# A change to a kernel

A Trainium2 kernel in Tile for eight cores. Each change is traced through the code before it is run; then its result is given, and at the end why.

## The inputs

From the reference program:

~~~python
kernel_name = 'mk_conv_seq_d2_conv_nhwc768_r4_cd877f'
~~~

The reference program's inputs, by name, type and shape, before any split over the cores:

~~~text
x: bfloat16 [8, 16, 16, 192]
L0_conv_qkv_w: bfloat16 [192, 576]
L0_conv_qkv_b: bfloat16 [576]
L0_conv_proj_w: bfloat16 [192, 192]
L0_conv_proj_b: bfloat16 [192]
L0_conv_rel_pos_h: bfloat16 [27, 16]
L0_conv_rel_pos_w: bfloat16 [27, 16]
L0_conv_norm1_w: bfloat16 [192]
L0_conv_norm1_b: bfloat16 [192]
L0_conv_norm2_w: bfloat16 [192]
L0_conv_norm2_b: bfloat16 [192]
L0_conv_fc1_w: bfloat16 [192, 768]
L0_conv_fc1_b: bfloat16 [768]
L0_conv_fc2_w: bfloat16 [768, 192]
L0_conv_fc2_b: bfloat16 [192]
L1_conv_wq: bfloat16 [192, 576]
L1_conv_bq: bfloat16 [576]
L1_conv_wk: bfloat16 [192, 576]
L1_conv_bk: bfloat16 [576]
L1_conv_wv: bfloat16 [192, 576]
L1_conv_bv: bfloat16 [576]
L1_conv_rel_pos_0: bfloat16 [31, 48]
L1_conv_rel_pos_1: bfloat16 [31, 48]
L1_conv_wo: bfloat16 [576, 192]
L1_conv_bo: bfloat16 [192]
L1_conv_ln1_scale: bfloat16 [192]
L1_conv_ln1_offset: bfloat16 [192]
L1_conv_ln2_scale: bfloat16 [192]
L1_conv_ln2_offset: bfloat16 [192]
L1_conv_w1: bfloat16 [192, 768]
L1_conv_b1: bfloat16 [768]
L1_conv_w2: bfloat16 [768, 192]
L1_conv_b2: bfloat16 [192]
~~~

## The kernel

This version passes the check below.

~~~python
import numpy as np
import ml_dtypes
from concourse import mybir
from concourse.kernels.custom_comms.operand import get_peer_info
from concourse.libnrt import PhysicalAddress, logical_to_physical_core_id
BF = mybir.dt.bfloat16
F32 = mybir.dt.float32
AX = mybir.AxisListType
ALU = mybir.AluOpType
ACT = mybir.ActivationFunctionType
def input_shard_spec():
    return {"x": (("core_a", "core_b", "hbm"), None, None, None)}
def _key_orders():
    grid = [(a, b) for a in range(14) for b in range(14)]
    common = [(a, b) for a in range(2, 14) for b in range(2, 14)][:98]
    cset = set(common)
    real = [
        None,
        [(a, b) for a in range(14) for b in range(2)],
        [(a, b) for a in range(2) for b in range(14)],
        [(a, b) for a in range(2) for b in range(2)],
    ]
    orders = [grid]
    for w in (1, 2, 3):
        rs = set(real[w])
        rest = [k for k in grid if k not in rs and k not in cset]
        orders.append(real[w] + rest + common)
    for o in orders:
        assert len(o) == 196 and len(set(o)) == 196
    return orders
def _consts():
    orders = _key_orders()
    parts = {}
    parts["ident"] = np.eye(128)
    wq = [(r * 16 + c) for r in range(14) for c in range(14)]
    win = wq + [r * 16 + c for r in range(14) for c in (14, 15)]
    win += [r * 16 + c for r in (14, 15) for c in range(14)] + [r * 16 + c for r in (14, 15) for c in (14, 15)]
    assert sorted(win) == list(range(256))
    e0 = np.zeros((32, 4, 196))
    for w in range(4):
        for n, (a, b) in enumerate(orders[w]):
            e0[a, w, n] = 1
            e0[16 + b, w, n] = 1
            e0[31, w, n] = 1
    parts["e0"] = np.tile(e0.reshape(32, -1), (4, 1))
    na = np.zeros((128, 112))
    nb = np.zeros((128, 112))
    ncw = np.zeros((128, 3, 32))
    for n, t in enumerate(win):
        if n < 112:
            na[t, n] = -1
        elif n < 196:
            nb[t - 128, n - 112] = -1
        elif n < 224:
            nb[96 + n - 196, n - 112] = -1
        else:
            for g in range(3):
                ncw[32 * g + n - 224, g, n - 224] = -1
    parts["na"], parts["nb"], parts["nc"] = na, nb, ncw.reshape(128, -1)
    perm = np.zeros((128, 5, 256))
    for n, t in enumerate(win):
        if n < 128:
            perm[n, 0, t] = 1
        else:
            w = 0 if n < 196 else 1 if n < 224 else 2 if n < 252 else 3
            perm[n - 128, 1 + w, t] = 1
    for s, (lo, hi) in enumerate(PERM_RANGES):
        assert perm[:, s, :lo].sum() == 0 and perm[:, s, hi:].sum() == 0
        parts["perm%d" % s] = perm[:, s, lo:hi]
    parts["nident"] = -np.eye(128)
    e1 = np.zeros((32, 256))
    for a in range(16):
        for b in range(16):
            e1[a, a * 16 + b] = 1
            if b < 15:
                e1[16 + b, a * 16 + b] = 1
    e1[31] = 1
    e1v = np.zeros((128, 2, 256))
    for e in range(2):
        for v in range(2):
            e1v[64 * e + 32 * v : 64 * e + 32 * v + 32, v] = e1
    parts["e1"] = e1v.reshape(128, -1)
    offs, o = {}, 0
    for k, v in parts.items():
        offs[k] = (o, v.shape[1])
        o += v.shape[1]
    arr = np.concatenate(list(parts.values()), axis=1).astype(ml_dtypes.bfloat16)
    sel0 = np.zeros((31, 14, 14))
    for hq in range(14):
        for j in range(14):
            sel0[hq - j + 13, hq, j] = 1
    sel1h = np.zeros((31, 16, 32))
    sel1w = np.zeros((31, 16, 32))
    for hq in range(16):
        for j in range(16):
            sel1h[hq - j + 15, hq, j] += 1
            sel1w[hq, hq, j] += 1
            if j < 15:
                sel1w[hq - j + 15, hq, 16 + j] += 1
                sel1w[hq, hq, 16 + j] -= 1
    sel = np.concatenate([sel0.reshape(31, -1), sel1h.reshape(31, -1), sel1w.reshape(31, -1)], axis=1).astype(ml_dtypes.bfloat16)
    return arr, offs, sel
PERM_RANGES = ((0, 146), (146, 222), (14, 224), (224, 254), (238, 256))
WINS = ((0, 14, 0, 14, 0, 196), (0, 14, 14, 16, 196, 28), (14, 16, 0, 14, 224, 28), (14, 16, 14, 16, 252, 4))
def kernel(tc, ins, outs):
    nc = tc.nc
    x_in, out = ins["x"], outs[0]
    carr, coffs, sel_np = _consts()
    cdram = nc.inline_tensor(carr, name="kconsts")
    sdram = nc.inline_tensor(sel_np, name="ksel")
    from contextlib import ExitStack
    with ExitStack() as es:
        cp = es.enter_context(tc.tile_pool(name="cp", bufs=1))
        wk = es.enter_context(tc.tile_pool(name="wk", bufs=1))
        pt = es.enter_context(tc.tile_pool(name="pt", bufs=8))
        ps = es.enter_context(tc.psum_pool(name="ps", bufs=8))
        mine = wk.tile([128, 2, 192], BF, name="mine")
        with tc.manual_schedule():
            _body(tc, nc, ins, x_in, cdram, coffs, sdram, sel_np.shape[1], cp, wk, pt, ps, mine)
        every = wk.tile([128, 8, 384], BF, name="every")
        minef = mine[:].rearrange("p t c -> p (t c)")
        ob = out[:, :, :, :].rearrange("b h w c -> b (h w c)").rearrange("b (p x) -> p b x", p=128)
        def route(src, dst):
            info = get_peer_info(src, dst)
            return dict(pid=info.peer_pid, routing_id=info.peer_routing_id, dma_engine_mask=info.peer_dma_mask)
        with tc.collective(replica_groups=[list(range(8))], shared_outs=[every[:]], sems=1) as cc:
            (recv,) = cc.sems
            for arm in tc.SwitchCoreId([mybir.EngineType.Pool, mybir.EngineType.SP], n=256):
                rank = arm.logical % 8
                chip = [_address(arm, arm.logical - rank + r) for r in range(8)]
                assert chip[rank].phys == arm.pa.phys
                if rank:
                    cc.remote_dma(every[:, rank, :], minef, remote_sem=recv, **route(arm.pa, chip[0]))
                else:
                    cc.wait_entry_barrier(synchronizes=[every[:]])
                    nc.sync.dma_start(out=ob[:, 0, :], in_=minef)
                    n = sum(bin(route(chip[r], chip[0])["dma_engine_mask"]).count("1") for r in range(1, 8))
                    cc.wait_inc(recv, n, acquire=[every[:]])
                    nc.sync.dma_start(out=ob[:, 1:8, :], in_=every[:, 1:8, :])
def _address(arm, logical):
    phys = logical_to_physical_core_id(logical, arm.node_id_4)
    return PhysicalAddress.from_phys(phys, arm.pa.node_id)
def _body(tc, nc, ins, x_in, cdram, coffs, sdram, nsel, cp, wk, pt, ps, mine):
    V, A, P, T, S = nc.vector, nc.scalar, nc.gpsimd, nc.tensor, nc.sync
    def bank():
        return ps.tile([128, 512], F32, name="s")
    def mm(o, lhsT, rhs, start=False, stop=False):
        T.matmul(o, lhsT=lhsT, rhs=rhs, start=start, stop=stop, skip_group_check=True)
    ncon = max(o + n for o, n in coffs.values())
    ct = cp.tile([128, ncon], BF, name="ct")
    def C(k):
        o, n = coffs[k]
        return ct[:, o : o + n]
    def load_c(first, last):
        lo, hi = coffs[first][0], coffs[last][0] + coffs[last][1]
        S.dma_start(out=ct[:, lo:hi], in_=cdram[:, lo:hi])
    x_sb = wk.tile([128, 2, 192], BF, name="x_sb")
    xf = x_in[:, :, :, :].rearrange("b h w c -> (b h w) c")
    S.dma_start(out=x_sb[:], in_=xf.rearrange("(p t) c -> p t c", p=128))
    A.preload_act_table_set("natural_log_exp_and_others")
    lnv = cp.tile([96, 16], BF, name="lnv")
    lnf = cp.tile([96, 16], F32, name="lnf")
    def load_vec2(i, name, eng):
        eng.dma_start(out=lnv[:, 2 * i : 2 * i + 2], in_=ins[name][:].rearrange("(c p) -> p c", p=96))
    load_vec2(0, "L0_conv_norm1_w", P)
    load_vec2(1, "L0_conv_norm1_b", P)
    load_c("ident", "ident")
    r0 = cp.tile([31, 2, 16], BF, name="r0")
    r1 = cp.tile([31, 2, 48], BF, name="r1")
    selt = cp.tile([31, nsel], BF, name="selt")
    S.dma_start(out=r0[0:27, 0, :], in_=ins["L0_conv_rel_pos_h"][:, :])
    S.dma_start(out=r0[0:27, 1, :], in_=ins["L0_conv_rel_pos_w"][:, :])
    S.dma_start(out=selt[0:27, 0:196], in_=sdram[0:27, 0:196])
    def load_k(t, w, b=None):
        if b is not None:
            S.dma_start(out=t[96:97, 0, :], in_=ins[b][:].unsqueeze(0))
        S.dma_start(out=t[0:96, :, :], in_=ins[w][:, :].rearrange("(k p) c -> p k c", p=96))
    wqkv = cp.tile([97, 2, 576], BF, name="wqkv")
    load_k(wqkv, "L0_conv_qkv_w", "L0_conv_qkv_b")
    load_c("e0", "nc")
    load_c("perm0", "perm4")
    wproj = cp.tile([65, 3, 192], BF, name="wproj")
    S.dma_start(out=wproj[0:64, :, :], in_=ins["L0_conv_proj_w"][:, :].rearrange("(g p) c -> p g c", p=64))
    S.dma_start(out=wproj[64:65, 0, :], in_=ins["L0_conv_proj_b"][:].unsqueeze(0))
    for i, nm in enumerate(("L0_conv_norm2_w", "L0_conv_norm2_b", "L1_conv_ln1_scale", "L1_conv_ln1_offset", "L1_conv_ln2_scale", "L1_conv_ln2_offset")):
        load_vec2(2 + i, nm, S)
    def load_mlp(w1, b1, w2, b2, tag):
        t1 = cp.tile([97, 2, 768], BF, name=tag + "w1")
        load_k(t1, w1, b1)
        t2 = cp.tile([128, 6, 192], BF, name=tag + "w2")
        S.dma_start(out=t2[:], in_=ins[w2][:, :].rearrange("(k p) c -> p k c", p=128))
        tb = cp.tile([128, 192], BF, name=tag + "b2")
        S.dma_start(out=tb[:], in_=ins[b2][:].unsqueeze(0).to_broadcast([128, 192]))
        return t1, t2, tb
    mlp0 = load_mlp("L0_conv_fc1_w", "L0_conv_fc1_b", "L0_conv_fc2_w", "L0_conv_fc2_b", "m0")
    for j, nm in enumerate(("L1_conv_rel_pos_0", "L1_conv_rel_pos_1")):
        S.dma_start(out=r1[:, j, :], in_=ins[nm][:, :])
    S.dma_start(out=selt[:, 196:], in_=sdram[:, 196:])
    wl1 = []
    for n in "qkv":
        t = cp.tile([97, 2, 592], BF, name="wl1" + n)
        S.dma_start(out=t[96:97, 0, 0:576], in_=ins["L1_conv_b" + n][:].unsqueeze(0))
        S.dma_start(out=t[0:96, :, 0:576], in_=ins["L1_conv_w" + n][:, :].rearrange("(k p) c -> p k c", p=96))
        wl1.append(t)
    load_c("nident", "e1")
    wo = [cp.tile([97, 192], BF, name="woA"), cp.tile([96, 5, 192], BF, name="woB")]
    S.dma_start(out=wo[0][0:96, :], in_=ins["L1_conv_wo"][0:96, :])
    S.dma_start(out=wo[1][:], in_=ins["L1_conv_wo"][96:576, :].rearrange("(k p) c -> p k c", p=96))
    S.dma_start(out=wo[0][96:97, :], in_=ins["L1_conv_bo"][:].unsqueeze(0))
    mlp1 = load_mlp("L1_conv_w1", "L1_conv_b1", "L1_conv_w2", "L1_conv_b2", "m1")
    def zero(eng, ap):
        eng.memset(ap.bitcast(F32), 0.0)
    zt = cp.tile([128, 256], BF, name="zt")
    zero(V, zt[:])
    eps = cp.tile([128, 1], F32, name="eps")
    V.memset(eps[:], 1e-5)
    e96 = cp.tile([97, 1], BF, name="e96")
    V.memset(e96[:], 0.0)
    V.memset(e96[96:97, :], 1.0)
    BDJ = 14 * 128 + 16
    bd0 = cp.tile([128, 2 * BDJ], BF, name="bd0")
    zero(V, bd0[:, 0:BDJ])
    xn = [cp.tile([97, 2, 256], BF, name=f"xn{i}") for i in range(4)]
    P.memset(xn[0][96:97, 0, :], 1.0)
    zero(P, bd0[:, BDJ : 2 * BDJ])
    q1z = wk.tile([128, 3, 128], BF, name="q1z")
    rw1 = wk.tile([128, 3, 128], BF, name="rw1")
    on0 = [wk.tile([128, 6, 64], BF, name=f"on0_{g}") for g in range(3)]
    qz = wk.tile([128, 3, 2, 32], BF, name="qz")
    rz = wk.tile([128, 3, 2, 32], BF, name="rz")
    mxW = cp.tile([128, 7, 128], BF, name="mxW")
    zero(P, mxW[:].rearrange("p a b -> p (a b)"))
    vv = cp.tile([98, 2, 12, 4, 17], BF, name="vv")
    for z in (q1z, rw1):
        zero(P, z[:].rearrange("p g n -> p (g n)"))
    zero(P, qz[:].rearrange("p g k n -> p (g k n)"))
    zero(P, rz[:].rearrange("p g k n -> p (g k n)"))
    P.memset(vv[:, :, :, :, 16], 1.0)
    vl1 = cp.tile([128, 2, 12, 49], BF, name="vl1")
    bd1 = [cp.tile([128, 16, 160], BF, name="bd1h"), cp.tile([128, 16, 160], BF, name="bd1w")]
    oT0 = [cp.tile([65, 256], BF, name=f"oT0{g}") for g in range(3)]
    oTA = cp.tile([97, 256], BF, name="oTA")
    held = [bank()]
    def R(t):
        return held[0][:, 192 * t : 192 * t + 192]
    def alt(ap, t):
        return ap.rearrange("p (n t) -> p t n", t=2)[:, t, :]
    def warm(slot, into=None):
        n = FILL[slot]
        if n:
            b = into if into is not None else bank()
            for _ in range(n):
                mm(b[:, 0:256], zt[:, 0:128], zt[:], start=True, stop=True)
    def layernorm(src, li, idx, after=None, mid=None):
        w, bvec = lnf[:, 4 * li : 4 * li + 2], lnf[:, 4 * li + 2 : 4 * li + 4]
        st = wk.tile([128, 2, 6], F32, name=f"st{idx}")
        mv = wk.tile([128, 2, 2], F32, name=f"mv{idx}")
        rs = wk.tile([128, 2], F32, name=f"rs{idx}")
        xh = [wk.tile([128, 192], BF, name=f"xh{idx}_{t}") for t in range(2)]
        for t in range(2):
            V.bn_stats(st[:, t, :], src(t))
            V.bn_aggr(mv[:, t, :], st[:, t, :])
            A.activation(rs[:, t : t + 1], mv[:, t, 1:2], ACT.Ln, bias=eps[:])
            A.activation(rs[:, t : t + 1], rs[:, t : t + 1], ACT.Exp, scale=-0.5)
        if after is not None:
            A.preload_act_table(after)
        warm(f'ln{idx}a', held[0] if idx == 0 else None)
        b = [bank(), bank()]
        for t in range(2):
            V.tensor_scalar(xh[t][:], src(t), mv[:, t, 0:1], rs[:, t : t + 1], op0=ALU.subtract, op1=ALU.mult)
            for c in range(2):
                if idx == 0 and t == 1 and c == 0:
                    warm('ln0t', held[0])
                mm(alt(b[c][0:96, 0:256], t), xh[t][:, 96 * c : 96 * c + 96], C("ident"), start=True, stop=True)
        if mid:
            mid()
        V.tensor_scalar(xn[idx][0:96, 0, :], b[0][0:96, 0:256], w[:, 0:1], bvec[:, 0:1], op0=ALU.mult, op1=ALU.add)
        A.activation(xn[idx][0:96, 1, :], b[1][0:96, 0:256], ACT.Identity, bias=bvec[:, 1:2], scale=w[:, 1:2])
        warm(f'ln{idx}b', held[0] if idx == 0 else None)
    def xs(idx, ck, sl=slice(0, 256)):
        return xn[idx][0 : 97 - ck, ck, sl]
    def wsl(t, ck, sl):
        return t[0 : 97 - ck, ck, sl]
    def mlp(idx, m, func, tag, after_gelu):
        w1, w2, b2 = m
        hT = wk.tile([128, 6, 256], BF, name=tag + "hT")
        for t in range(2):
            mm(R(t), C("ident"), b2[:])
        for j in range(3):
            b = bank()
            for u in range(2):
                k = 2 * j + u
                for ck in range(2):
                    mm(b[:, 256 * u : 256 * u + 256], wsl(w1, ck, slice(128 * k, 128 * k + 128)), xs(idx, ck), start=(ck == 0), stop=(ck == 1))
            A.activation(hT[:, 2 * j : 2 * j + 2, :], b[:].rearrange("p (u t) -> p u t", u=2), func)
        after_gelu()
        warm(f'ge{idx}')
        for k in range(6):
            for t in range(2):
                mm(R(t), alt(hT[:, k, :], t), w2[:, k, :], stop=(k == 5))
    def grid(ap):
        return ap.rearrange("p (r c) -> p r c", c=16)
    def grid3(ap):
        return ap.rearrange("p g (r c) -> p g r c", c=16)
    bt = [bank(), bank()]
    def bd_mm():
        for j in range(2):
            for i in range(4):
                mm(bt[i // 2][32 * i : 32 * i + 16, 256 * j : 256 * j + 196], r0[0:27, j, :], selt[0:27, 0:196], start=True, stop=True)
    def bd_evac(eng, i):
        eng(
            bd0[32 * i : 32 * i + 16, :].rearrange("p (j x) -> p j x", j=2)[:, :, 0 : 14 * 128].rearrange("p j (a b) -> p j a b", b=128)[:, :, :, 32 * i : 32 * i + 14],
            bt[i // 2][32 * i : 32 * i + 16, :].rearrange("p (j x) -> p j x", j=2)[:, :, 0:196].rearrange("p j (a b) -> p j a b", b=14),
        )
    def ln0_mid():
        bd_mm()
        V.tensor_copy(lnf[:, 0:4], lnv[:, 0:4])
    layernorm(lambda t: x_sb[:, t, :], 0, 0, mid=ln0_mid)
    b = bank()
    for h in range(12):
        i, g = h % 4, h // 4
        mm(b[32 * i : 32 * i + 32, g : g + 1], wqkv[0:97, 0, 192 + 16 * h : 192 + 16 * h + 32], e96[:], start=True, stop=True)
    bks = wk.tile([128, 3], F32, name="bks")
    kT = wk.tile([128, 3, 784], BF, name="kT")
    for i in range(2):
        bd_evac(A.copy, i)
        bd_evac(V.tensor_copy, 2 + i)
    V.tensor_scalar(bks[:], b[:, 0:3], 0.25, None, op0=ALU.mult)
    xw = cp.tile([97, 2, 352], BF, name="xw")
    def x_win(w):
        ra, rb, ca, cb, f0, m = WINS[w]
        P.tensor_copy(xw[0:96, :, f0 : f0 + m].rearrange("p k (r c) -> p k r c", c=cb - ca), grid3(xn[0][0:96])[:, :, ra:rb, ca:cb])
    def k_pads(i):
        lo, hi = ((224, 392), (420, 588), (592, 784))[i]
        P.tensor_copy(kT[:, :, lo:hi], bks[:].unsqueeze(2).to_broadcast([128, 3, hi - lo]))
    P.memset(xw[96:97, 0, :], 1.0)
    P.memset(xw[0:96, :, 256:352], 0.0)
    x_win(0)
    k_pads(0)
    qT = wk.tile([128, 3, 256], BF, name="qT")
    qW = wk.tile([128, 3, 60], BF, name="qW")
    def proj4(b, u, s, g):
        for ck in range(2):
            for i in range(4):
                c0 = 192 * s + 16 * (4 * g + i)
                mm(b[32 * i : 32 * i + 32, 256 * u : 256 * u + 256], wsl(wqkv, ck, slice(c0, c0 + 32)), xs(0, ck), start=(ck == 0), stop=(ck == 1))
    bq = [bank(), bank()]
    proj4(bq[0], 0, 0, 0)
    proj4(bq[0], 1, 0, 1)
    proj4(bq[1], 0, 0, 2)
    bk = [bank(), bank()]
    proj4(bk[0], 0, 1, 0)
    proj4(bk[0], 1, 1, 1)
    proj4(bk[1], 0, 1, 2)
    A.copy(qT[:, 0:2, :], bq[0][:].rearrange("p (u t) -> p u t", u=2))
    V.tensor_copy(qT[:, 2, :], bq[1][:, 0:256])
    def q_win(w):
        ra, rb, ca, cb, f0, m = WINS[w]
        P.tensor_copy(qW[:, :, f0 - 196 : f0 - 196 + m].rearrange("p g (r c) -> p g r c", c=cb - ca), grid3(qT[:])[:, :, ra:rb, ca:cb])
    P.tensor_copy(q1z[:, :, 96:128].rearrange("p g (r c) -> p g r c", c=2), grid3(qT[:])[:, :, :, 14:16])
    for w in (1, 2, 3):
        q_win(w)
    k_pads(1)
    k_pads(2)
    for w in (1, 2, 3):
        x_win(w)
    def k_evac(eng, w, bb, g0, n):
        ra, rb, ca, cb, f0, m = WINS[w]
        if True:
            sg = grid3(bb[:, 0 : 256 * n].rearrange("p (u t) -> p u t", u=n))
            for u in range(n if w == 0 else 1):
                us = slice(u, u + 1) if w == 0 else slice(0, n)
                dst = kT[:, g0 + us.start : g0 + us.stop, 196 * w : 196 * w + m].rearrange("p u (r c) -> p u r c", c=cb - ca)
                if eng is A:
                    A.mul(dst, sg[:, us, ra:rb, ca:cb], 0.25)
                else:
                    V.tensor_scalar(dst, sg[:, us, ra:rb, ca:cb], 0.25, None, op0=ALU.mult)
    for w in (0, 2, 3, 1):
        k_evac(A, w, bk[0], 0, 2)
        k_evac(V, w, bk[1], 2, 1)
    warm('qk', held[0])
    relS = wk.tile([128, 3, 256], BF, name="relS")
    for u in range(2):
        rp = bank()
        rp4 = rp[:, 0:384].rearrange("p (g t) -> p g t", g=3)
        for r in range(8):
            row = 8 * u + r
            hq = row if row < 14 else row - 14
            mm(rp4[:, :, 16 * r : 16 * r + 16], bd0[:, 128 * hq : 128 * hq + 128], qT[:, :, 16 * row : 16 * row + 16], start=(r == 0))
        for c in range(16):
            wq_ = c if c < 14 else c - 14
            mm(
                grid3(rp4)[:, :, :, c], bd0[:, 1792 + 128 * wq_ : 1792 + 128 * wq_ + 128],
                grid3(qT[:])[:, :, 8 * u : 8 * u + 8, c], stop=(c == 15),
            )
        (A.copy if u else V.tensor_copy)(relS[:, :, 128 * u : 128 * u + 128], rp4)
    V.tensor_copy(rw1[:, :, 96:128].rearrange("p g (r c) -> p g r c", c=2), grid3(relS[:])[:, :, :, 14:16])
    E0 = C("e0")
    def quad(mk_out, g, lq, w, qk, start=False):
        for i in range(4):
            if qk:
                r = slice(32 * i, 32 * i + 16)
                mm(mk_out(i), lq(r), kT[r, g, 196 * w : 196 * w + 196], start=start)
            else:
                r = slice(32 * i, 32 * i + 32)
                mm(mk_out(i), lq(r), E0[r, 196 * w : 196 * w + 196], stop=True)
    def nm_col(i):
        return slice(32 * i + 31, 32 * i + 32)
    def scores0(g):
        bs = [bank() for _ in range(4)]
        quad(lambda i: bs[i][:, 0:196], g, lambda r: qT[r, g, 0:128], 0, True, True)
        quad(lambda i: bs[i][0:96, 196:392], g, lambda r: qT[r, g, 128:224], 0, True)
        quad(lambda i: bs[i][:, 196:392], g, lambda r: q1z[r, g, :], 1, True)
        quad(lambda i: bs[i][:, 0:196], g, lambda r: relS[r, g, 0:128], 0, False)
        quad(lambda i: bs[i][0:96, 196:392], g, lambda r: relS[r, g, 128:224], 0, False)
        quad(lambda i: bs[i][:, 196:392], g, lambda r: rw1[r, g, :], 1, False)
        return bs
    def max0(g, bs):
        for i in range(4):
            V.tensor_reduce(mxW[:, 2 * g : 2 * g + 2, nm_col(i)], bs[i][:, 0:392].rearrange("p (s k) -> p s k", s=2), axis=AX.X, op=ALU.max)
    def win23(eng, dst, src_):
        for k, (ca, cb, n0) in enumerate(((0, 14, 0), (14, 16, 28))):
            eng(dst[:, :, k, n0 : n0 + 2 * (cb - ca)].rearrange("p g (r c) -> p g r c", r=2), grid3(src_[:])[:, :, 14:16, ca:cb])
    win23(P.tensor_copy, qz, qT)
    win23(P.tensor_copy, rz, relS)
    warm('rel', held[0])
    bs0 = scores0(0)
    max0(0, bs0)
    bvm, bvp = bank(), bank()
    def vmm(o, w, a, n, start):
        for ck in range(2):
            f0 = WINS[w][4] + a
            mm(o[0:n, :], xw[0 : 97 - ck, ck, f0 : f0 + n], wsl(wqkv, ck, slice(384, 576)), start=(start and ck == 0), stop=(ck == 1))
    for kt in range(2):
        vmm(bvm[:, 192 * kt : 192 * kt + 192], 0, 98 * kt, 98, kt == 0)
    mm(bvp[0:98, 0:192], e96[:].to_broadcast([97, 98]), wqkv[0:97, 0, 384:576], start=True, stop=True)
    vmm(bvp[:, 192:384], 3, 0, 98, False)
    A.copy(vv[:, :, :, 0, 0:16], bvm[0:98, 0:384].rearrange("p (k h d) -> p k h d", k=2, d=16))
    vsrc = bvp[0:98, 0:192].rearrange("p (h d) -> p h d", d=16)
    for kt in range(2):
        A.copy(vv[:, kt, :, 1:4, 0:16], vsrc.unsqueeze(2).to_broadcast([98, 12, 3, 16]))
    A.copy(vv[0:4, 0, :, 3, 0:16], bvp[0:4, 192:384].rearrange("p (h d) -> p h d", d=16))
    warm('c', held[0])
    bsc = [bank(), bank(), bank(), bank()]
    for qk in (True, False):
        src_ = qz if qk else rz
        for k in range(2):
            for g in range(3):
                quad(lambda i: bsc[i][32 * g : 32 * g + 32, 0:196], g, lambda r: src_[r, g, k, :], 2 + k, qk, k == 0)
    for i in range(4):
        V.tensor_reduce(mxW[0:96, 6, nm_col(i)], bsc[i][0:96, 0:196], axis=AX.X, op=ALU.max)
    warm('sc1', held[0])
    max0(1, scores0(1))
    def nb0_mm(g):
        nb = held[0]
        for n, (ra, rb, ca, cb, f0, m) in enumerate(WINS):
            mm(nb[:, f0 : f0 + m].rearrange("p (r c) -> p r c", c=cb - ca), C("ident"), grid3(relS[:])[:, g, ra:rb, ca:cb], start=(n == 0))
        mm(nb[:, 0:112], mxW[:, 2 * g, :], C("na"))
        mm(nb[:, 112:224], mxW[:, 2 * g + 1, :], C("nb"))
        mm(nb[:, 224:256], mxW[:, 6, :], C("nc")[:, 32 * g : 32 * g + 32], stop=True)
        relN = wk.tile([128, 256], BF, name=f"relN{g}")
        return nb, relN
    PIECES = [(0, 98 * kt, 256 * kt, 0, 196) for kt in range(2)]
    PIECES += [(w, 0, WINS[w][4], WINS[w][4], WINS[w][5]) for w in (1, 2, 3)] + [(1, 98, 256 + 196, 196, 60)]
    def st0(g, relN):
        hb = [bank() for _ in range(4)]
        for n, (w, k0, o0, f0, m) in enumerate(PIECES):
            ks = slice(196 * w + k0, 196 * w + k0 + 98)
            for i, b in enumerate(hb):
                r = slice(32 * i, 32 * i + 16)
                q = grid(qT[r, g, :])[:, 0:14, 0:14] if f0 == 0 else qW[r, g, f0 - 196 : f0 - 196 + m]
                mm(b[0:98, o0 : o0 + m], kT[r, g, ks], q, start=(n == 0))
        for (w, k0, o0, f0, m) in PIECES:
            ks = slice(196 * w + k0, 196 * w + k0 + 98)
            for i, b in enumerate(hb):
                r = slice(32 * i, 32 * i + 32)
                mm(b[0:98, o0 : o0 + m], E0[r, ks], relN[r, f0 : f0 + m], stop=True)
        return hb
    def ex0(b):
        p = pt.tile([98, 512], BF, name="p")
        A.activation(p[:], b[0:98, :], ACT.Exp)
        return p
    def pv0(g, ob, i, p):
        h = 4 * g + i
        for kt in range(2):
            mm(ob[:, 17 * i : 17 * i + 17], p[:, 256 * kt : 256 * kt + 128], vv[:, kt, h, 0, :], start=(kt == 0), stop=(kt == 1))
        for kt in range(2):
            mm(ob[:, 68 + 68 * i : 136 + 68 * i], p[:, 256 * kt + 128 : 256 * kt + 256], vv[:, kt, h, :, :].rearrange("p w d -> p (w d)"), start=(kt == 0), stop=(kt == 1))
    def norm0(g, ob):
        ov = ob[:, 0:340].rearrange("p (s d) -> p s d", d=17)
        rc = wk.tile([128, 20], F32, name=f"rc{g}")
        on = on0[g]
        V.reciprocal(rc[:], ov[:, :, 16])
        V.tensor_tensor(
            on[:, 0, :].rearrange("p (i d) -> p i d", d=16), ov[:, 0:4, 0:16], rc[:, 0:4].unsqueeze(2).to_broadcast([128, 4, 16]), op=ALU.mult,
        )
        V.tensor_tensor(
            on[:, 1:5, :].rearrange("p w (i d) -> p i w d", d=16),
            ov[:, 4:20, 0:16].rearrange("p (i w) d -> p i w d", w=4),
            rc[:, 4:20].rearrange("p (i w) -> p i w", w=4).unsqueeze(3).to_broadcast([128, 4, 4, 16]),
            op=ALU.mult,
        )
        return on
    def perm0(on):
        b = bank()
        for s, (lo, hi) in enumerate(PERM_RANGES):
            mm(b[:, lo:hi], on[:, s : s + 2, :].rearrange("p a b -> p (a b)"), C("perm%d" % s), start=(s == 0), stop=(s == 4))
        return b
    late = []
    def statics(n):
        for _ in range(n):
            if late:
                late.pop(0)()
    late.append(lambda: P.memset(oT0[0][64:65, :], 1.0))
    for g in range(3):
        late.append(lambda g=g: P.memset(on0[g][:, 5, :], 0.0))
    for g in (1, 2):
        late.append(lambda g=g: P.memset(oT0[g][64:65, :], 0.0))
        late.append(lambda g=g: P.memset(wproj[64:65, g, :], 0.0))
    for t_ in xn[1:]:
        late.append(lambda t_=t_: P.memset(t_[96:97, 0, :], 1.0))
    late.append(lambda: P.tensor_copy(lnf[:, 4:16], lnv[:, 4:16]))
    late.append(lambda: P.memset(oTA[96:97, :], 1.0))
    late.append(lambda: P.memset(vl1[:, :, :, 48], 1.0))
    for t_ in bd1:
        late.append(lambda t_=t_: zero(P, t_[:].rearrange("p a b -> p (a b)")))
    for t_ in wl1[0:2]:
        late.append(lambda t_=t_: P.memset(t_[:, :, 576:592], 0.0))
    statics(99)
    def rel_evac(nbr, eng=V.tensor_copy):
        eng(nbr[1][:], nbr[0][:, 0:256])
        return nbr[1]
    def oT_evac(g, bp):
        A.copy(oT0[g][0:64, :], bp[0:64, 0:256])
    def v_small():
        bvw = bank()
        for w in (1, 2):
            vmm(bvw[:, 192 * (w - 1) : 192 * w], w, 0, 98, w == 1)
        A.copy(vv[0:28, 0, :, 1:3, 0:16].rearrange("p h w d -> p w h d"), bvw[0:28, 0:384].rearrange("p (w h d) -> p w h d", w=2, d=16))
    def pv0_all(g, pl):
        ob = bank()
        for i in range(4):
            pv0(g, ob, i, pl[i])
        return norm0(g, ob)
    def proj0(g):
        for t in range(2):
            mm(R(t), alt(oT0[g][:], t), wproj[:, g, :], stop=(g == 2))
    warm('nb0', held[0])
    relN = rel_evac(nb0_mm(0), A.copy)
    v_small()
    hb = st0(0, relN)
    pl = [ex0(b) for b in hb]
    relN = rel_evac(nb0_mm(1))
    max0(2, scores0(2))
    warm('st1', held[0])
    hb = st0(1, relN)
    pl0, pl = pl, [ex0(b) for b in hb]
    warm('nb2', held[0])
    relN = rel_evac(nb0_mm(2))
    on = pv0_all(0, pl0)
    warm('st2', None)
    hb = st0(2, relN)
    pm = perm0(on)
    on = pv0_all(1, pl)
    pl = [ex0(b) for b in hb]
    oT_evac(0, pm)
    for t in range(2):
        mm(R(t), C("ident"), x_sb[:, t, :], start=(t == 0))
    warm('pm1', None)
    oT_evac(1, perm0(on))
    proj0(0)
    on_prev = pv0_all(2, pl)
    proj0(1)
    warm('on2', None)
    bp = perm0(on_prev)
    A.copy(oT0[2][0:64, :], bp[0:64, 0:256])
    warm('oT2', None)
    proj0(2)
    layernorm(R, 1, 1, after=ACT.Gelu)
    btl = []
    def bd1_mm():
        for j in range(2):
            b = bank()
            for e in range(2):
                mm(b[64 * e : 64 * e + 48, :], r1[:, j, :], selt[:, 196 + 512 * j : 708 + 512 * j], start=True, stop=True)
            btl.append(b)
        A.preload_act_table_set("natural_log_exp_and_others")
    def bd1_evac(eng, j, e):
        eng(bd1[j][64 * e : 64 * e + 48, :, 32 + 64 * e : 64 + 64 * e], btl[j][64 * e : 64 * e + 48, :].rearrange("p (a b) -> p a b", b=32))
    mlp(1, mlp0, ACT.Gelu, "m0", bd1_mm)
    for j in range(2):
        for e in range(2):
            bd1_evac(A.copy, j, e)
    layernorm(R, 2, 2)
    q1 = wk.tile([128, 6, 256], BF, name="q1")
    k1 = wk.tile([128, 6, 256], BF, name="k1")
    sc = float(48 ** -0.5)
    for s, dst in ((0, q1), (1, k1)):
        for j in range(3):
            b = bank()
            for u in range(2):
                for ck in range(2):
                    for e in range(2):
                        c0 = 48 * (4 * j + 2 * u + e)
                        mm(b[64 * e : 64 * e + 64, 256 * u : 256 * u + 256], wsl(wl1[s], ck, slice(c0, c0 + 64)), xs(2, ck), start=(ck == 0), stop=(ck == 1))
            src_ = b[:].rearrange("p (u t) -> p u t", u=2)
            d_ = dst[:, 2 * j : 2 * j + 2, :]
            if s == 0:
                (V.tensor_copy if j == 1 else A.copy)(d_, src_)
            elif j == 1:
                A.mul(d_, src_, sc)
            else:
                V.tensor_scalar(d_, src_, sc, None, op0=ALU.mult)
    relS1 = wk.tile([128, 3, 256], BF, name="relS1")
    q1v = q1[:].rearrange("p (g v) t -> p v g t", v=2)
    q1g = q1[:].rearrange("p (g v) (r c) -> p v g r c", v=2, c=16)
    for u in range(2):
        rp = bank()
        rp4 = rp[:, 0:384].rearrange("p (g t) -> p g t", g=3)
        for r in range(8):
            row = 8 * u + r
            for v in range(2):
                mm(rp4[:, :, 16 * r : 16 * r + 16], bd1[0][:, row, 32 - 32 * v : 160 - 32 * v], q1v[:, v, :, 16 * row : 16 * row + 16], start=(r == 0 and v == 0))
        for c in range(16):
            for v in range(2):
                mm(grid3(rp4)[:, :, :, c], bd1[1][:, c, 32 - 32 * v : 160 - 32 * v], q1g[:, v, :, 8 * u : 8 * u + 8, c], stop=(c == 15))
        (A.copy if u else V.tensor_copy)(relS1[:, :, 128 * u : 128 * u + 128], rp4)
    E1 = C("e1").rearrange("p (v k) -> p v k", v=2)
    on1 = wk.tile([128, 2, 576], BF, name="on1")
    oB1 = wk.tile([96, 5, 256], BF, name="oB1")
    def pair1(g, v, swap, rel):
        bs = [bank() for _ in range(2)]
        for tl in range(2):
            sl = slice(128 * tl, 128 * tl + 128)
            for e in range(2):
                r = slice(64 * e, 64 * e + 48)
                a, c = (k1, q1) if swap else (q1, k1)
                mm(bs[e][:, 256 * tl : 256 * tl + 256], a[r, 2 * g + v, sl], c[r, 2 * g + v, :], start=(tl == 0))
        for tl in range(2):
            sl = slice(128 * tl, 128 * tl + 128)
            for e in range(2):
                rr = slice(64 * e, 64 * e + 64)
                l, rh = (E1[rr, v, sl], rel(rr, slice(0, 256))) if swap else (rel(rr, sl), E1[rr, v, :])
                mm(bs[e][:, 256 * tl : 256 * tl + 256], l, rh, stop=True)
        return bs
    def scores1(g, v):
        bs = pair1(g, v, False, lambda rr, sl: relS1[rr, g, sl])
        for e in range(2):
            V.tensor_reduce(
                mxW[:, 2 * g : 2 * g + 2, 64 * e + 32 * v + 31 : 64 * e + 32 * v + 32], bs[e][:].rearrange("p (s k) -> p s k", s=2), axis=AX.X, op=ALU.max
            )
    def nb1(g, v):
        nb = bank()
        mm(nb[:, 0:256], C("ident"), relS1[:, g, :], start=True)
        for qt in range(2):
            mm(nb[:, 128 * qt : 128 * qt + 128], mxW[:, 2 * g + qt, :], C("nident"), stop=True)
        relN = wk.tile([128, 256], BF, name=f"relM{g}{v}")
        A.copy(relN[:], nb[:, 0:256])
        return relN
    def st1(g, v, relN):
        bs = pair1(g, v, True, lambda rr, sl: relN[rr, sl])
        pl = []
        for e in range(2):
            p = pt.tile([128, 512], BF, name="p")
            A.activation(p[:], bs[e][:], ACT.Exp)
            pl.append((2 * v + e, p))
        return pl
    def pv1(g, ob, pl):
        for i, p in pl:
            for qt in range(2):
                o = ob[:, 196 * qt + 49 * i : 196 * qt + 49 * i + 49]
                for kt in range(2):
                    mm(o, p[:, 256 * kt + 128 * qt : 256 * kt + 128 * qt + 128], vl1[:, kt, 4 * g + i, :], start=(kt == 0), stop=(kt == 1))
    def norm1(g, ob):
        ov = ob[:, 0:392].rearrange("p (s d) -> p s d", d=49)
        rc = wk.tile([128, 8], F32, name=f"rd{g}")
        V.reciprocal(rc[:], ov[:, :, 48])
        for qt in range(2):
            V.tensor_tensor(
                on1[:, qt, 192 * g : 192 * g + 192].rearrange("p (i d) -> p i d", d=48),
                ov[:, 4 * qt : 4 * qt + 4, 0:48], rc[:, 4 * qt : 4 * qt + 4].unsqueeze(2).to_broadcast([128, 4, 48]), op=ALU.mult,
            )
    def tr1(g):
        b2 = [bank(), bank()] if g == 2 else [bank()] * 2
        b = b2[0]
        for qt in range(2):
            for c in range(2):
                co = 0 if g == 2 else 256 * c
                mm(b2[c][0:96, co + 128 * qt : co + 128 * qt + 128], on1[:, qt, 192 * g + 96 * c : 192 * g + 96 * c + 96], C("ident"), start=True, stop=True)
        if g == 0:
            A.copy(oTA[0:96, :], b[0:96, 0:256])
            A.copy(oB1[:, 0, :], b[0:96, 256:512])
        elif g == 1:
            A.copy(oB1[:, 1:3, :], b[0:96, :].rearrange("p (u t) -> p u t", u=2))
        else:
            A.copy(oB1[:, 3, :], b[0:96, 0:256])
            V.tensor_copy(oB1[:, 4, :], b2[1][0:96, 0:256])
    def proj1(ks):
        for k in ks:
            for t in range(2):
                if k == 0:
                    mm(R(t), alt(oTA[:], t), wo[0][:])
                else:
                    mm(R(t), alt(oB1[:, k - 1, :], t), wo[1][:, k - 1, :], stop=(k == 5))
    def vals1(t):
        for hf in range(2):
            b = bank()
            o = b[:, 0:288]
            for ck in range(2):
                mm(o, xs(2, ck, slice(128 * t, 128 * t + 128)), wsl(wl1[2], ck, slice(288 * hf, 288 * hf + 288)), start=(ck == 0), stop=(ck == 1))
            A.copy(vl1[:, t, 6 * hf : 6 * hf + 6, 0:48], o.rearrange("p (h d) -> p h d", d=48))
    warm('rel1', None)
    scores1(0, 0)
    scores1(0, 1)
    vals1(0)
    relN = nb1(0, 0)
    vals1(1)
    scores1(1, 0)
    pl00 = st1(0, 0, relN)
    relN = nb1(0, 1)
    scores1(1, 1)
    pl01 = st1(0, 1, relN)
    ob = bank()
    pv1(0, ob, pl00)
    relN = nb1(1, 0)
    scores1(2, 0)
    pl10 = st1(1, 0, relN)
    pv1(0, ob, pl01)
    norm1(0, ob)
    relN = nb1(1, 1)
    scores1(2, 1)
    pl11 = st1(1, 1, relN)
    ob = bank()
    pv1(1, ob, pl10)
    relN = nb1(2, 0)
    pl20 = st1(2, 0, relN)
    tr1(0)
    pv1(1, ob, pl11)
    norm1(1, ob)
    relN = nb1(2, 1)
    pl21 = st1(2, 1, relN)
    ob = bank()
    pv1(2, ob, pl20)
    tr1(1)
    pv1(2, ob, pl21)
    norm1(2, ob)
    proj1(range(4))
    warm('on12', None)
    tr1(2)
    warm('oT12', None)
    proj1(range(4, 6))
    layernorm(R, 3, 3, after=ACT.Gelu_apprx_tanh)
    mlp(3, mlp1, ACT.Gelu_apprx_tanh, "m1", lambda: None)
    A.copy(mine[:], held[0][:, 0:384].rearrange("p (t c) -> p t c", t=2))
FILL = dict(
    ln0a=15, ln0t=1, ln0b=3, qk=2, rel=0, c=3, v=2, sc1=3, nb0=0, st0=3, st0b=2, pv0=0, nb1=2, st1=4, pv1=0, nb2=3, st2=0, pm1=2, pv2=0, on2=3, oT2=2,
    ln1a=8, ln1b=3, ge1=3, ln2a=14, ln2b=3, qkv1=0, rel1=2, s10=0, s11=0, on12=3, oT12=4, ln3a=12, ln3b=3, ge3=0,
)
~~~

## The check

Each version is built for the chip and then run in the instruction-level simulator with its race detector on. The run must end, and the outputs must be finite and agree with the reference within bounds. A version can fail by a data race, a semaphore race, a deadlock, NaN or inf, wrong values, a read of memory that it has not written, or a refusal by the build. The simulator fills memory that was never written with NaN and refuses most reads of bytes that still belong to an earlier tile. Tile gives a tile its slot at its first write; tiles of one tag take their slots in the order in which the code first writes them, while other ready work may be reordered; a deadlock over slots is found when the kernel is built.

## Change 1, to the kernel above

~~~diff
--- before.py
+++ after.py
@@ -76,9 +76,9 @@
                 e1[16 + b, a * 16 + b] = 1
     e1[31] = 1
     e1v = np.zeros((128, 2, 256))
-    for e in range(2):
-        for v in range(2):
-            e1v[64 * e + 32 * v : 64 * e + 32 * v + 32, v] = e1
+    for v in range(2):
+        for e in range(2):
+            e1v[64 * v + 32 * e : 64 * v + 32 * e + 32, e] = e1
     parts["e1"] = e1v.reshape(128, -1)
     offs, o = {}, 0
     for k, v in parts.items():
@@ -237,7 +237,8 @@
     zero(P, rz[:].rearrange("p g k n -> p (g k n)"))
     P.memset(vv[:, :, :, :, 16], 1.0)
     vl1 = cp.tile([128, 2, 12, 49], BF, name="vl1")
-    bd1 = [cp.tile([128, 16, 160], BF, name="bd1h"), cp.tile([128, 16, 160], BF, name="bd1w")]
+    bd1 = [cp.tile([128, 16, 64], BF, name="bd1h"), cp.tile([128, 16, 64], BF, name="bd1w")]
+    mx1 = [cp.tile([128, 2, 128], BF, name=f"mx1_{i}") for i in range(6)]
     oT0 = [cp.tile([65, 256], BF, name=f"oT0{g}") for g in range(3)]
     oTA = cp.tile([97, 256], BF, name="oTA")
     held = [bank()]
@@ -522,6 +523,8 @@
     late.append(lambda: P.tensor_copy(lnf[:, 4:16], lnv[:, 4:16]))
     late.append(lambda: P.memset(oTA[96:97, :], 1.0))
     late.append(lambda: P.memset(vl1[:, :, :, 48], 1.0))
+    for t_ in mx1:
+        late.append(lambda t_=t_: zero(P, t_[:].rearrange("p a b -> p (a b)")))
     for t_ in bd1:
         late.append(lambda t_=t_: zero(P, t_[:].rearrange("p a b -> p (a b)")))
     for t_ in wl1[0:2]:
@@ -530,16 +533,18 @@
     def rel_evac(nbr, eng=V.tensor_copy):
         eng(nbr[1][:], nbr[0][:, 0:256])
         return nbr[1]
-    def oT_evac(g, bp):
-        A.copy(oT0[g][0:64, :], bp[0:64, 0:256])
+    def oT_evac(g, bp, eng=A.copy):
+        eng(oT0[g][0:64, :], bp[0:64, 0:256])
     def v_small():
         bvw = bank()
         for w in (1, 2):
             vmm(bvw[:, 192 * (w - 1) : 192 * w], w, 0, 98, w == 1)
         A.copy(vv[0:28, 0, :, 1:3, 0:16].rearrange("p h w d -> p w h d"), bvw[0:28, 0:384].rearrange("p (w h d) -> p w h d", w=2, d=16))
-    def pv0_all(g, pl):
+    def pv0_all(g, pl, before_last=None):
         ob = bank()
         for i in range(4):
+            if i == 3 and before_last:
+                before_last()
             pv0(g, ob, i, pl[i])
         return norm0(g, ob)
     def proj0(g):
@@ -560,16 +565,14 @@
     on = pv0_all(0, pl0)
     warm('st2', None)
     hb = st0(2, relN)
-    pm = perm0(on)
+    oT_evac(0, perm0(on), V.tensor_copy)
     on = pv0_all(1, pl)
     pl = [ex0(b) for b in hb]
-    oT_evac(0, pm)
     for t in range(2):
         mm(R(t), C("ident"), x_sb[:, t, :], start=(t == 0))
+    proj0(0)
     warm('pm1', None)
-    oT_evac(1, perm0(on))
-    proj0(0)
-    on_prev = pv0_all(2, pl)
+    on_prev = pv0_all(2, pl, lambda on=on: oT_evac(1, perm0(on)))
     proj0(1)
     warm('on2', None)
     bp = perm0(on_prev)
@@ -586,7 +589,7 @@
             btl.append(b)
         A.preload_act_table_set("natural_log_exp_and_others")
     def bd1_evac(eng, j, e):
-        eng(bd1[j][64 * e : 64 * e + 48, :, 32 + 64 * e : 64 + 64 * e], btl[j][64 * e : 64 * e + 48, :].rearrange("p (a b) -> p a b", b=32))
+        eng(bd1[j][64 * e : 64 * e + 48, :, 32 * e : 32 * e + 32], btl[j][64 * e : 64 * e + 48, :].rearrange("p (a b) -> p a b", b=32))
     mlp(1, mlp0, ACT.Gelu, "m0", bd1_mm)
     for j in range(2):
         for e in range(2):
@@ -620,40 +623,39 @@
         for r in range(8):
             row = 8 * u + r
             for v in range(2):
-                mm(rp4[:, :, 16 * r : 16 * r + 16], bd1[0][:, row, 32 - 32 * v : 160 - 32 * v], q1v[:, v, :, 16 * row : 16 * row + 16], start=(r == 0 and v == 0))
+                mm(rp4[64 * v : 64 * v + 64, :, 16 * r : 16 * r + 16], bd1[0][:, row, :], q1v[:, v, :, 16 * row : 16 * row + 16], start=(r == 0))
         for c in range(16):
             for v in range(2):
-                mm(grid3(rp4)[:, :, :, c], bd1[1][:, c, 32 - 32 * v : 160 - 32 * v], q1g[:, v, :, 8 * u : 8 * u + 8, c], stop=(c == 15))
+                mm(grid3(rp4)[64 * v : 64 * v + 64, :, :, c], bd1[1][:, c, :], q1g[:, v, :, 8 * u : 8 * u + 8, c], stop=(c == 15))
         (A.copy if u else V.tensor_copy)(relS1[:, :, 128 * u : 128 * u + 128], rp4)
-    E1 = C("e1").rearrange("p (v k) -> p v k", v=2)
+    E1 = C("e1").rearrange("p (e k) -> p e k", e=2)
     on1 = wk.tile([128, 2, 576], BF, name="on1")
     oB1 = wk.tile([96, 5, 256], BF, name="oB1")
-    def pair1(g, v, swap, rel):
+    def pair1(g, d, swap, rel):
         bs = [bank() for _ in range(2)]
         for tl in range(2):
             sl = slice(128 * tl, 128 * tl + 128)
             for e in range(2):
                 r = slice(64 * e, 64 * e + 48)
                 a, c = (k1, q1) if swap else (q1, k1)
-                mm(bs[e][:, 256 * tl : 256 * tl + 256], a[r, 2 * g + v, sl], c[r, 2 * g + v, :], start=(tl == 0))
+                mm(bs[e][:, 256 * tl : 256 * tl + 256], a[r, 2 * g + (e ^ d), sl], c[r, 2 * g + (e ^ d), :], start=(tl == 0))
         for tl in range(2):
             sl = slice(128 * tl, 128 * tl + 128)
             for e in range(2):
-                rr = slice(64 * e, 64 * e + 64)
-                l, rh = (E1[rr, v, sl], rel(rr, slice(0, 256))) if swap else (rel(rr, sl), E1[rr, v, :])
+                rr = slice(64 * (e ^ d), 64 * (e ^ d) + 64)
+                l, rh = (E1[rr, e, sl], rel(rr, slice(0, 256))) if swap else (rel(rr, sl), E1[rr, e, :])
                 mm(bs[e][:, 256 * tl : 256 * tl + 256], l, rh, stop=True)
         return bs
-    def scores1(g, v):
-        bs = pair1(g, v, False, lambda rr, sl: relS1[rr, g, sl])
+    def scores1(g, d):
+        bs = pair1(g, d, False, lambda rr, sl: relS1[rr, g, sl])
         for e in range(2):
-            V.tensor_reduce(
-                mxW[:, 2 * g : 2 * g + 2, 64 * e + 32 * v + 31 : 64 * e + 32 * v + 32], bs[e][:].rearrange("p (s k) -> p s k", s=2), axis=AX.X, op=ALU.max
-            )
+            c = 64 * (e ^ d) + 32 * e + 31
+            V.tensor_reduce(mx1[2 * g + d][:, :, c : c + 1], bs[e][:].rearrange("p (s k) -> p s k", s=2), axis=AX.X, op=ALU.max)
     def nb1(g, v):
         nb = bank()
         mm(nb[:, 0:256], C("ident"), relS1[:, g, :], start=True)
         for qt in range(2):
-            mm(nb[:, 128 * qt : 128 * qt + 128], mxW[:, 2 * g + qt, :], C("nident"), stop=True)
+            mm(nb[:, 128 * qt : 128 * qt + 128], mx1[2 * g + v][:, qt, :], C("nident"), stop=True)
         relN = wk.tile([128, 256], BF, name=f"relM{g}{v}")
         A.copy(relN[:], nb[:, 0:256])
         return relN
@@ -663,7 +665,7 @@
         for e in range(2):
             p = pt.tile([128, 512], BF, name="p")
             A.activation(p[:], bs[e][:], ACT.Exp)
-            pl.append((2 * v + e, p))
+            pl.append((2 * (e ^ v) + e, p))
         return pl
     def pv1(g, ob, pl):
         for i, p in pl:
~~~

### Trace

1. Hunks in order.
 - `_consts`: `e1v` now puts `e1` at rows `64 * v + 32 * e`, plane `e`; the width stays 512.
 - Tiles: `bd1` shrinks to `[128, 16, 64]`; six `mx1_i` of `[128, 2, 128]` are added in `cp`.
 - `late`: six Pool memsets of `mx1`.
 - `oT_evac` gains `eng`, and `pv0_all` gains `before_last`.
 - Layer 0 tail: `perm0` of group 0 is evacuated at once by Vector; `proj0(0)` moves up; `perm0` of group 1 runs inside `pv0_all(2)`.
 - `bd1_evac`: destination columns `32 * e`.
 - `relS1`: output partitions `64 * v`, 64 wide, with a start per v.
 - `pair1`, `scores1`, `nb1`, `st1`: pairs are indexed by d, with v = e ^ d.

2. Space: `bd1` loses 2·16·96·2 = 6144 bytes per partition and `mx1` adds 6·256·2 = 3072. SBUF use falls.

3. Do all the `mx1` bytes have a writer? `zero` bitcasts 256 bf16 elements to 128 fp32 and clears the whole tile. `statics(99)` pops the entire list, which is far shorter than 99, before `nb0_mm(0)`. The `tensor_reduce` writes come later in program order, and Tile tracks the WAW from Pool to Vector. `bd1` is also zeroed whole: 1024 bf16, an even count. This closes at `for t_ in mx1:`.

4. Layout of `relS1`. `bd1_evac` puts rows 64e..64e+47 into columns 32e..32e+31; source and destination are both [48,16,32]. With `bd1[0][:, row, :]` as lhsT (K=128, M=64) and `q1v[:, v, ...]` as rhs, output column 32e+j contracts only rows of head half e. The destination is `rp4[64 * v : 64 * v + 64]`, so the value for (v,e,j) is at partition 64v+32e+j. `e1v` has `e1` at rows 64v+32e in plane e, so the placements match. Rows 48..63 of each half of `q1` hold finite products (the last head reads columns 528..591, of which 576..591 are memset), and `bd1` is zero there.

5. Written-bits of `rp`. At r=0, v=0 the start clears quadrants 0 and 1 of the bank; at r=0, v=1 it clears quadrants 2 and 3. The Trainium skill's PSUM page limits a zero region to the bank times the quadrants written, so v=1 does not erase v=0. At r=1..7 the columns 16r..16r+15 of each g have clear bits and are overwritten; then c=0..15 adds to every column with the bit set. The old `start=(r == 0 and v == 0)` would have left quadrants 2 and 3 uncleared, and the new condition is the one required. Output bases 0 and 64 with width 64 are legal column tiles, and K is the whole array, so these are column tiles, not row tiles.

6. `pair1` values. For d=0, e=0: v=0, `q1[0:48, 2g]`, rel rows 0..63, plane 0. For d=0, e=1: v=1, `q1[64:112, 2g+1]`, rel rows 64..127, plane 1. For d=1, e=0: v=1, `q1[0:48, 2g+1]`, rel rows 64..127, plane 0. For d=1, e=1: v=0, `q1[64:112, 2g]`, rel rows 0..63, plane 1. Plane e is zero at the 32 rows of the other e, so each product picks rows 64v+32e..+31. Both operands use `rr`, so base partitions agree. In the bank, `start=(tl == 0)` clears the bits, tl=1 overwrites the upper 256 columns, and the rel matmuls add.

7. Maximum row. `e1[31]` is 1 and the selector leaves column 31 zero, so `relS1` row 31 of each block is 0 in the first pass. `scores1` writes column 64(e^d)+32e+31: for d=0 columns 31 and 127; for d=1 columns 95 and 63. These are exactly the rows 64v+32e+31 that `st1` uses. `nb1(g, d)` reads `mx1[2 * g + d]`; the other two columns are zero from the memset, and the corresponding rows meet zeros of plane e. Index 2g+d runs 0..5. The calls keep `scores1(g, d)` ahead of `nb1(g, d)`, including (2,1). Values hold.

8. Head numbers. The q1 loop stores head 4j+2u+e at index 2j+u, so index 2g+v, half e is head 4g+2v+e. `pl.append((2 * (e ^ v) + e, p))` gives 0 and 3 for d=0, and 2 and 1 for d=1. `pv1` writes each of the four column blocks once per qt, and every two-matmul group finishes before the next start. All four are present before `norm1`.

9. Is there a bank conflict between row tiles in `pair1` with d=1? Bank `bs[0]` takes q·k from rows 0..47 and rel from rows 64..127; `bs[1]` takes the reverse. The old code kept each row half on one bank. The PSUM page warns that TensorE writes from different row tiles into one bank at the same time collide, and Tile gives two TensorE instructions queue order only. Sequence: M1 (rows 0, bank 0), M2 (64, 1), M3 (0, 0), M4 (64, 1), N1 (64, 0), N2 (0, 1), N3 (64, 0), N4 (0, 1). The nearest hostile pairs are M3 with N1 and M4 with N2. N1 needs the row half M4 is streaming through, and M4 ends no earlier than M3, since the TensorE page states matmuls start and end in program order. N2 cannot start before N1, which itself follows M4. Each pair is thus separated by a full 256-column stream on a shared row half. Overlap is not expected, although no semaphore orders it. A detector treating any two unsynchronised row tiles in a bank as a conflict could still object; this stays the main risk.

10. Layer 0 tail. `oT_evac(0, perm0(on), V.tensor_copy)`: PE's `perm0` waits for `norm0(0)`, already earlier on Vector; the copy precedes `norm0(1)`, so there is no cycle. A Vector read of fp32 PSUM into bf16 SBUF is legal. `proj0(0)` follows the x_sb matmuls, whose `start=(t == 0)` opens `held[0]` after the `relN` evacuation of group 2. Row 64 of `oT0[0]` was memset to 1.0 in `late`.

11. Inside `pv0_all(2)`, the lambda binds `on=on` to group 1's tile at the call. `perm0` takes a new bank between i=2 and i=3; `ob` is a different bank, so its starts and sums are unaffected. Scalar's copy to `oT0[1]` comes before `proj0(1)`. `on0[g]` are separate tiles per group.

12. Slots of `s` (8): at the first moved `perm0`, `held`, four `hb` and the perm bank are live, then `ob` of group 1 makes seven at most; the readers of older tiles are already issued. In `pv0_all(2)`, `held`, `ob` and the perm bank are live, the `hb` tiles having been read by `ex0`. The `p` tiles: group 2's four reuse group 0's slots after `pv0_all(0)`. No slot waits on a later instruction of its own queue.

13. Weighing: constants, bits, indices, slots and first writes all agree. The riskiest access is the rel matmul of `pair1` with d=1, into a bank the other row half has just written; in-order matmuls and M4's use of N1's rows close it in time. The forecast is a pass, with a bank conflict as the remaining alternative.

Verdict before the run: it passes the check (chance of passing: 77 in 100).

### Result

The version failed with a data race.

~~~text
concourse.bass_interp.WorkerRaceCondition: Worker process crashed during simulation: 1 (exit code 1), 2 (exit code 1), 3 (exit code 1), 4 (exit code 1), 5 (exit code 1), 6 (exit code 1), 7 (exit code 1), 8 (exit code 1)
Worker 1 raised bass_rust.PsumBankConflict: PSUM bank conflict (core 0): PE WRITE(s_1250) and the earlier PE WRITE(s_1250) both use PSUM bank 5, partitions 0-31, and nothing orders them: the earlier instruction is PE instruction #1508 and engine PE is only synchronized with PE instructions through #1482. PSUM collision: two Tensor Engine matmuls from different row tiles (stationary operands at SBUF partitions 0 and 64, tiling mode 64x128) write the same PSUM bank quadrant (partitions 0-127 and 0-127) without ordering. The PE array runs different row tiles of one tiling mode concurrently; on tr [cut]
Prior Instruction I-1254 :  PE Matmult out=[dt.float32@s_1250_set+256:[[512, 128], [1, 256]]] in=[dt.bfloat16@k1_1071_set+256:[[1536, 48], [1, 256]], dt.bfloat16@q1_1070_set+384:[[1536, 48], [1, 128]]] start_tensor_calc=False stop_tensor_calc=False tile_size=(64, 128) tile_position=(0, 0) ldweights=False  layer=timed_kernel
Current Instruction I-1256 :  PE Matmult out=[dt.float32@s_1250_set:[[512, 128], [1, 256]]] in=[dt.bfloat16@ct_109_set+152368:[[2352, 64], [1, 256]], dt.bfloat16@relS1_1132_set+49152:[[768, 64], [1, 128]]] start_tensor_calc=False stop_tensor_calc=True tile_size=(64, 128) tile_position=(64, 0) ldweights=False  layer=timed_kernel
Prior Instruction Traceback:
File "kernel.py", line 119, in kernel
_body(tc, nc, ins, x_in, cdram, coffs, sdram, sel_np.shape[1], cp, wk, pt, ps, mine)
File "kernel.py", line 716, in _body
scores1(0, 1)
File "kernel.py", line 650, in scores1
bs = pair1(g, d, False, lambda rr, sl: relS1[rr, g, sl])
~~~

## Trying a fix

Step 9 found it: I-1254, row tile (0, 0), is its M3; I-1256, tile (64, 0), is N1, both into s_1250, bank 5. Shared rows give no recognised ordering. relS1 must sit at 64e+32v, so each bank keeps one row half in both pair1 directions.

~~~diff
--- before.py
+++ after.py
@@ -79,5 +79,5 @@
     for v in range(2):
         for e in range(2):
-            e1v[64 * v + 32 * e : 64 * v + 32 * e + 32, e] = e1
+            e1v[64 * e + 32 * v : 64 * e + 32 * v + 32, v] = e1
     parts["e1"] = e1v.reshape(128, -1)
     offs, o = {}, 0
@@ -624,13 +624,17 @@
             row = 8 * u + r
             for v in range(2):
-                mm(rp4[64 * v : 64 * v + 64, :, 16 * r : 16 * r + 16], bd1[0][:, row, :], q1v[:, v, :, 16 * row : 16 * row + 16], start=(r == 0))
+                for e in range(2):
+                    p0 = 64 * e + 32 * v
+                    mm(rp4[p0 : p0 + 32, :, 16 * r : 16 * r + 16], bd1[0][:, row, 32 * e : 32 * e + 32], q1v[:, v, :, 16 * row : 16 * row + 16], start=(r == 0))
         for c in range(16):
             for v in range(2):
-                mm(grid3(rp4)[64 * v : 64 * v + 64, :, :, c], bd1[1][:, c, :], q1g[:, v, :, 8 * u : 8 * u + 8, c], stop=(c == 15))
+                for e in range(2):
+                    p0 = 64 * e + 32 * v
+                    mm(grid3(rp4)[p0 : p0 + 32, :, :, c], bd1[1][:, c, 32 * e : 32 * e + 32], q1g[:, v, :, 8 * u : 8 * u + 8, c], stop=(c == 15))
         (A.copy if u else V.tensor_copy)(relS1[:, :, 128 * u : 128 * u + 128], rp4)
-    E1 = C("e1").rearrange("p (e k) -> p e k", e=2)
+    E1 = C("e1").rearrange("p (v k) -> p v k", v=2)
     on1 = wk.tile([128, 2, 576], BF, name="on1")
     oB1 = wk.tile([96, 5, 256], BF, name="oB1")
-    def pair1(g, d, swap, rel):
+    def pair1(g, v, swap, rel):
         bs = [bank() for _ in range(2)]
         for tl in range(2):
@@ -639,17 +643,17 @@
                 r = slice(64 * e, 64 * e + 48)
                 a, c = (k1, q1) if swap else (q1, k1)
-                mm(bs[e][:, 256 * tl : 256 * tl + 256], a[r, 2 * g + (e ^ d), sl], c[r, 2 * g + (e ^ d), :], start=(tl == 0))
+                mm(bs[e][:, 256 * tl : 256 * tl + 256], a[r, 2 * g + v, sl], c[r, 2 * g + v, :], start=(tl == 0))
         for tl in range(2):
             sl = slice(128 * tl, 128 * tl + 128)
             for e in range(2):
-                rr = slice(64 * (e ^ d), 64 * (e ^ d) + 64)
-                l, rh = (E1[rr, e, sl], rel(rr, slice(0, 256))) if swap else (rel(rr, sl), E1[rr, e, :])
+                rr = slice(64 * e, 64 * e + 64)
+                l, rh = (E1[rr, v, sl], rel(rr, slice(0, 256))) if swap else (rel(rr, sl), E1[rr, v, :])
                 mm(bs[e][:, 256 * tl : 256 * tl + 256], l, rh, stop=True)
         return bs
-    def scores1(g, d):
-        bs = pair1(g, d, False, lambda rr, sl: relS1[rr, g, sl])
+    def scores1(g, v):
+        bs = pair1(g, v, False, lambda rr, sl: relS1[rr, g, sl])
         for e in range(2):
-            c = 64 * (e ^ d) + 32 * e + 31
-            V.tensor_reduce(mx1[2 * g + d][:, :, c : c + 1], bs[e][:].rearrange("p (s k) -> p s k", s=2), axis=AX.X, op=ALU.max)
+            c = 64 * e + 32 * v + 31
+            V.tensor_reduce(mx1[2 * g + v][:, :, c : c + 1], bs[e][:].rearrange("p (s k) -> p s k", s=2), axis=AX.X, op=ALU.max)
     def nb1(g, v):
         nb = bank()
@@ -666,5 +670,5 @@
             p = pt.tile([128, 512], BF, name="p")
             A.activation(p[:], bs[e][:], ACT.Exp)
-            pl.append((2 * (e ^ v) + e, p))
+            pl.append((2 * v + e, p))
         return pl
     def pv1(g, ob, pl):
~~~

Every bank of pair1 now takes both products from row half e. The compact bd1, the six mx1 tiles and the layer 0 tail stay. The relS1 loops grow from 96 to 192 matmuls, K=128 and M=32, from one row tile; each start clears only its own quadrant, as in proj4. Space is unchanged. The remaining risk is a later fault in layer 1 that the race hid; a pass is much likelier. Chance of passing: 92 in 100.

The patched version passed the check.

The pass confirms that keeping each `pair1` bank on one row half removes the conflict in both directions; the patched version was not run on a chip. It cures the fault and adds no wait. It gives up the `e ^ d` pairing and the 64-wide `relS1` outputs, doubling those matmuls. "relS1 must sit at 64e+32v" is too strong: a completion wait between the two writes would also order them. The same loops leave M4 and N2 unordered in `bs[1]` as well, and they serve every call with d=1, swapped or not; the patch removes all of these pairs.

## Why change 1 failed

The deciding rule is in the message and in the Trainium skill's PSUM page: different row tiles may not access one bank at the same time, and software must order them. Queue order is not accepted for this, and disjoint columns do not help. Before the change `r` and `rr` both began at `64 * e`, so each bank had one row half. Whether this sequence collides on a chip is unclear and not run: the skill page measured the error for such writes when they overlap, but the matmul between them may keep them apart.

The trace in hindsight. Step 9 went wrong. It found the exact pair, yet closed it with "Each pair is thus separated by a full 256-column stream on a shared row half". The stream cited is M4's, on the other row half from M3, so it can run beside M3; it is no interval after M3's end. For M4 and N2 the stream between is N1's, and N2 is on the other row half from N1, so it can run beside N1 in the same way. The in-order start and end of matmuls was then taken as the ordering that the page demands of software, although step 9 had itself said that Tile gives only queue order there and that a detector might object. Comparing `r` with `rr`, both feeding `bs[e]`, was enough to forecast this failure. Step 13 repeated the error. The column tiles of step 5 were not at fault in themselves, since they use the whole contraction height; but their placement at 64v+32e puts the rel rows in row half v while the q·k rows stay in row half e, and these differ whenever v and e differ, whichever way the heads are paired, so the patched version changes it too. The byte counts of step 2 and the seven banks of step 12 recount correctly.

To carry over. When a change re-pairs operands across row halves, list for each PSUM bank the start partitions of every matmul that writes it. If two row tiles of one tiling mode meet in one bank and quadrant, in-order issue on TensorE is not an ordering the checker accepts.
